# A change to a kernel

A Trainium2 kernel in raw Bass. Each change is traced through the code before it is run; then its result is given, and at the end why.

## The inputs

From the reference program:

~~~python
kernel_name = 'mk_vit_tower_cls_d1_tok_img256_r4_bac19c'
~~~

The reference program's inputs, by name, type and shape:

~~~text
x: float32 [8, 64, 128, 64]
cls_tok: float32 [1, 1, 64]
L0_tok_W: float32 [64, 1152]
L0_attn_WQ: float32 [64, 64]
L0_attn_WK: float32 [64, 64]
L0_attn_WV: float32 [64, 64]
L0_ffn_Wr: float32 [64, 8]
L0_ffn_br: float32 [8]
L0_ffn_W1: float32 [8, 64, 64]
L0_ffn_b1: float32 [8, 64]
L0_ffn_g1: float32 [8, 64]
L0_ffn_be1: float32 [8, 64]
L0_ffn_m1: float32 [8, 64]
L0_ffn_v1: float32 [8, 64]
L0_ffn_W2: float32 [8, 64, 64]
L0_ffn_b2: float32 [8, 64]
L0_ffn_g2: float32 [8, 64]
L0_ffn_be2: float32 [8, 64]
L0_ffn_m2: float32 [8, 64]
L0_ffn_v2: float32 [8, 64]
L0_ffn_Wo: float32 [8, 64, 64]
L0_ffn_bo: float32 [8, 64]
~~~

## The kernel

This version passes the check below. Parts that the changes do not touch are left out, as marked.

~~~python
from contextlib import ExitStack
import numpy as np
import concourse.bass as bass
from concourse import mybir
F32 = mybir.dt.float32
F32R = mybir.dt.float32r
ALU = mybir.AluOpType
ACT = mybir.ActivationFunctionType
AX = mybir.AxisListType.X
NB, C, T, V = 8, 64, 128, 64
D = 64
NTOK = 16
PATCH = 16
STEP = 8
S = V * NTOK
# ... lines 16 to 20 left out
NEXP, NPAIR = 8, 4
CH = 512
QG = 4
SCALE = 1.0 / np.sqrt(D)
# ... lines 25 to 36 left out
def tower(nc, x, cls_tok, tok_W, WQ, WK, WV, Wr, br, W1, b1, g1, be1, m1, v1,
# ... lines 38 to 45 left out
    with ctx:
# ... lines 47 to 49 left out
        WB = XW[:, 0:4096].rearrange("p (e s) -> p e s", e=NEXP)
# ... lines 51 to 58 left out
        bo2 = sb("bo2", [64, 2, D])
# ... lines 60 to 71 left out
        E2T = sb("E2T", [128, NB, CH])
        h1 = [h_.rearrange("p (c a s) -> p c a s", c=2, a=NPAIR)
              for h_ in (sb("h1", [128, 2 * NPAIR * CH])[:, :], X1[:, :])]
# ... lines 75 to 91 left out
        W1f = sb("W1f", [128, NEXP * D])
        W2f = sb("W2f", [128, NPAIR, D])
        Wof = sb("Wof", [128, NEXP, D])
        c2sel = sb("c2sel", [64, NEXP * 24])
        negc2 = sb("negc2", [128, NEXP])
        WrB = sb("WrB", [128, 2 * NEXP])
        brB = sb("brB", [128, NEXP])
# ... lines 99 to 102 left out
        s1, c1 = bn_s[:, 0, :], bn_c[:, 0, :]
# ... lines 104 to 114 left out
        gl9 = sb("gl9", [128, 9, NEXP])
        gw9 = sb("gw9", [128, 9, NEXP])
# ... lines 117 to 124 left out
        t2c = sb("t2c", [64, NEXP, 8])
# ... lines 126 to 134 left out
        wTc = EPs[0:NEXP, CH:CH + 128]
        e2tok = e232[:, :, :].rearrange("p (i c) d -> p c i d", c=2)
        O32 = [xc[:, QG * i:QG * i + QG, :] for i in range(2)]
        t2 = [[PT[1][:, e, :] for e in range(NEXP)],
              [(EPs[:, CH * e:CH * e + CH] if e < 4 else t2b[:, e - 4, :]) for e in range(NEXP)]]
# ... lines 140 to 142 left out
        MM = pb("MM", [128, 2 * CH])
        M0, M1 = MM[:, 0:CH], MM[:, CH:2 * CH]
        L1p = [[Sp[i][:, CH * c:CH * c + CH] for c in range(2)] for i in range(2)]
        L2p = [[PTp[0][:, :], PTp[1][:, :]], L1p[0]]
        yP = [[M0, M1], L1p[1]]
        Q0, Q1 = L1p[1]
        ld_first, ld_w0, ld_w, ld_ffn, ld_bn, st_cls = (
            sem(n) for n in "ld_first ld_w0 ld_w ld_ffn ld_bn st_cls".split())
# ... lines 151 to 154 left out
        y_ready, z_done, zt_ready, h_done = (
            sem(n) for n in "y_ready z_done zt_ready h_done".split())
# ... lines 157 to 167 left out
        a0_done, ot_done, pv_done, pvs_done, h2_done = (
            sem(n) for n in "a0_done ot_done pv_done pvs_done h2_done".split())
# ... lines 170 to 175 left out
        l1_ready, h1_done, l2_ready, t_done = (
            sem(n) for n in "l1_ready h1_done l2_ready t_done".split())
# ... lines 178 to 180 left out
        st_half = [sem(f"st_half{c}") for c in range(2)]
        once = {
            "pool_steps": """const_set const_set const_set const_set ag_z gwp_z bo_z wr_z u0_z pick_made pick_made c_var c_rstd bn_var bn_m bn_rstd bn_scale bn_ms bn_shift
                bn_c2z bn_diag bn_w2
                k_h1 k_h2 t_pvs k_var k_rstd t_varA t_rstdA t_varB t_rstdB c_t""".split(),
            "act_steps": """c_sq a_copied a_copied a_copied a_copied bn_Tc c_e0Tc
# ... lines 187 to 196 stand in the diff
        def nth(step, n):
            engine, = (steps for steps in once.values() if step in steps)
            return [0, *(place + 1 for place, name in enumerate(engine) if name == step)][max(n, 0)]
        def up_to_last(batches):
            return min(batches, NB) if isinstance(batches, int) else batches
        def at(value):
# ... lines 203 to 222 left out
        def _(sp):
# ... lines 224 to 241 left out
            for half in range(2):
                sp.dma_start(W1f[64 * half:64 * half + 64, :].rearrange("p (e h) -> p e h", e=NEXP),
                               W1.rearrange("e d h -> d e h")).then_inc(ld_ffn, 16)
            for half in range(2):
                sp.dma_start(W2f[64 * half:64 * half + 64, :, :],
                               W2.rearrange("(a s) h k -> s h a k", s=2)[half, :, :, :]).then_inc(ld_ffn, 16)
            for half in range(2):
                sp.dma_start(Wof[64 * half:64 * half + 64, :, :], Wo.rearrange("e h k -> h e k")).then_inc(ld_ffn, 16)
            sp.wait_ge(pool_steps, nth("wr_z", 1))
            for c in range(2):
                sp.dma_start(WrB[64 * c:64 * c + 64, NEXP * c:NEXP * c + NEXP], Wr).then_inc(ld_ffn, 16)
            for c in range(2):
                sp.dma_start(bo2[NEXP * c:NEXP * c + NEXP, c, :], bo).then_inc(ld_ffn, 16)
            sp.dma_start(brB[:, :], br.rearrange("(a e) -> a e", a=1).to_broadcast([128, NEXP])).then_inc(ld_ffn, 16)
            with sp.Fori(1, NB // 2) as j:
# ... lines 257 to 264 left out
            with sp.Fori(0, NB) as b:
# ... lines 266 to 271 left out
        def _(pool):
# ... lines 273 to 279 left out
            pool.memset(bo2[:, :, :], 0.0).then_inc(pool_steps, 1)
# ... lines 281 to 288 left out
            for r in range(2):
                rows = slice(64 * r, 64 * r + 64)
                pool.tensor_copy(pick[rows, :, :, :], eye2[rows, 0:2 * NEXP].rearrange("p (c a s) -> p a c s", c=2, s=2)[:, :, :, r]
# ... lines 292 to 294 left out
            pool.tensor_scalar(st[:, 2, 0:1], st[:, 1, 0:1], 1.0 / D, EPS_LN, ALU.mult, ALU.add).then_inc(pool_steps, 1)
# ... lines 296 to 299 left out
            pool.tensor_scalar(bn[:, 1, :, :], bn[:, 1, :, :], 1.0, EPS_BN, ALU.mult, ALU.add).then_inc(pool_steps, 1)
# ... lines 301 to 309 left out
            pool.tensor_tensor(bn_c[:, :, :], bn[:, 2, :, :], bn[:, 4, :, :], ALU.add).then_inc(pool_steps, 1)
            pool.wait_ge(pool_steps, nth("bn_shift", 1))
            pool.memset(c2sel[:, :], 0.0).then_inc(pool_steps, 1)
# ... lines 313 to 315 left out
            def ln1_rstd(b):
                pool.wait_ge(n1_ss, at(b + 1))
                pool.sem_inc(passed_pool)
                pool.tensor_scalar(st[:, 2, :], st[:, 1, :], 1.0 / D, EPS_LN, ALU.mult, ALU.add).then_inc(n1_var, 1)
# ... lines 320 to 328 left out
            def add_rest(b, g):
# ... lines 330 to 335 left out
                pool.tensor_tensor(hb, hb, pv[:, :, :], ALU.add).then_inc(pvs_done, 1)
# ... lines 337 to 340 left out
                pool.tensor_tensor(hb, hb, ot[:, :, :], ALU.add).then_inc(h2_done, 1)
            def ln2_rstd(b):
                pool.wait_ge(n2_ss, at(b + 1))
                pool.sem_inc(passed_pool)
                pool.tensor_scalar(st2[:, 2, :], st2[:, 1, :], 1.0 / D, EPS_LN, ALU.mult, ALU.add).then_inc(n2_var, 1)
# ... lines 346 to 348 left out
            def feat_sum(b):
# ... lines 350 to 353 left out
                pool.tensor_tensor(facc[:, :, :], facc[:, :, :], E2T[:, bass.ds(b, 1), :], ALU.add).then_inc(facc_done, 1)
# ... lines 355 to 357 left out
            pool.wait_ge(ld_ffn, 16 * 11)
# ... lines 359 to 361 left out
            def body(b, q, first=False, last=False):
                late, end = 1 if first else 0, 1 if last else 0
                for t in range(NT):
                    if t < NT - 1:
                        tri(b, t + 1)
                    elif not last:
                        tri(b + 1, 0)
                    if not first:
                        if t == 2 + end:
                            add_rest(b - 1, 1)
                        if t == 5:
                            ln2_rstd(b - 1)
                        if t == 7 and not last:
                            feat_sum(b - 1)
                    if not last:
                        if t == 1 + late:
                            ln1_rstd(b + 1)
                    if t == 6 + late:
                        add_rest(b, 0)
                    if t == 4 and last:
                        class_h()
            def class_h():
                pool.wait_ge(dve_steps, nth("k_a0", 1))
                pool.tensor_tensor(ccx[:, :], v0B[0:8, :], clsS[:, 6:7].to_broadcast([8, D]), ALU.mult).then_inc(pool_steps, 1)
                pool.wait_ge(pool_steps, nth("k_h1", 1))
                pool.tensor_tensor(h2c[:, :], ccx[:, :], c0B[0:8, :], ALU.add).then_inc(pool_steps, 1)
            def class_rstd():
                pool.wait_ge(dve_steps, nth("k_ss", 1))
                pool.tensor_scalar(clsS[:, 10:11], clsS[:, 9:10], 1.0 / D, EPS_LN, ALU.mult, ALU.add).then_inc(pool_steps, 1)
                pool.wait_ge(pool_steps, nth("k_var", 1))
                pool.tensor_tensor(clsS[:, 11:12], clsS[:, 10:11], cst[0:8, 8:9], ALU.pow).then_inc(pool_steps, 1)
            body(0, 0, first=True)
            with pool.Fori(0, NB // 2 - 1) as j:
                body(2 * j + 1, 1)
                body(2 * j + 2, 0)
            body(NB - 1, 1, last=True)
# ... lines 398 to 401 left out
            pool.tensor_tensor(last, last, pv[:, :, :], ALU.add).then_inc(pool_steps, 1)
            class_rstd()
            for name, half in (("A", slice(0, QG)), ("B", slice(QG, NT))):
                pool.wait_ge(dve_steps, nth("t_ss" + name, 1))
                pool.tensor_scalar(st2[:, 2, half], st2[:, 1, half], 1.0 / D, EPS_LN, ALU.mult, ALU.add).then_inc(pool_steps, 1)
                pool.wait_ge(pool_steps, nth("t_var" + name, 1))
                pool.tensor_tensor(st2[:, 3, half], st2[:, 2, half], cst[:, 8:8 + QG], ALU.pow).then_inc(pool_steps, 1)
            def resid(b, c):
                hb = Hb(b, QG * c, QG)
                pool.tensor_tensor(hb, hb, wob[:, QG * c:QG * c + QG, :], ALU.add).then_inc(hw_done, 1)
# ... lines 412 to 415 left out
            pool.tensor_tensor(h2c[:, :], h2c[:, :], wob[0:8, NT, :], ALU.add).then_inc(hw_done, 1)
            with pool.Fori(0, NB) as b:
# ... lines 418 to 420 left out
        def _(act):
# ... lines 422 to 434 left out
            act.wait_ge(pe_steps, nth("a_ready", 1))
            for i in range(2):
                copy(A32[:, i, :], M1[:, 0:D]).then_inc(act_steps, 1)
            copy(AT32[:, :], M1[0:64, D:2 * D]).then_inc(act_steps, 1)
            copy(WVT[:, :], M1[:, 2 * D:3 * D]).then_inc(act_steps, 1)
            def z_copy(b):
                act.wait_ge(y_ready, at(b + 1))
                act.wait_ge(zt_ready, at(b))
                copy(Zv, M0[:, :].rearrange("p (n v) -> p v n", n=NTOK)).then_inc(z_done, 1)
            def h_copy(b):
                act.wait_ge(zt_ready, at(b + 1))
                copy(Hb(b).rearrange("p (c i) d -> p c i d", c=2), M0[:, :].rearrange("p (i c d) -> p c i d", c=2, d=D))\
                    .then_inc(h_done, 1)
# ... lines 448 to 450 left out
            def et_copy(b, q):
                act.wait_ge(et_ready, at(b + 1))
                copy(eT[q][:, :], M1[:, :]).then_inc(et_done, 1)
# ... lines 454 to 457 left out
            def g_copy(b, q, first=False):
                act.wait_ge(g_ready, at(b + 1))
                if first:
                    copy(G[q][:, 0:CH], M1[:, :]).then_inc(g0_done, 1)
                copy(G[q][:, CH:S], PTp[0][:, :]).then_inc(g1_done, 1)
                if not first:
                    copy(G[q][:, 0:CH], M1[:, :]).then_inc(g0_done, 1)
            def expo(b, q, t):
# ... lines 466 to 468 left out
                act.activation(EP[:, t % 2, n:n + 128], Sp[t % 2][:, n:n + 128], ACT.Exp, bias=negm[q][:, t:t + 1],
                               scale=SCALE).then_inc(exp_done, 1)
                if t > 0:
                    act.activation(EP[:, t % 2, 0:n], Sp[t % 2][:, 0:n], ACT.Exp, bias=negm[q][:, t:t + 1],
                                   scale=SCALE).then_inc(left_done, 1)
# ... lines 474 to 481 left out
            def u_copy(b, g):
                act.wait_ge(u_ready, at(2 * b + g + 1))
                act.wait_ge(o_ready, at(2 * b + g - 1))
                if g == 0:
                    act.wait_ge(pool_steps, nth("u0_z", 1))
                    copy(U2[0][0:64, :], M1[0:64, :]).then_inc(u_done, 1)
                    copy(U2[0][64:128, 128:CH], M1[64:128, 128:CH]).then_inc(u_done, 1)
                else:
                    copy(U2[1][:, :], M1[:, :]).then_inc(u_done, 1)
            def class_exp(b, g):
                act.wait_ge(p0_arg, at(2 * b + g + 1))
                act.activation(pz[:, 1, :], pz[:, 0, :], ACT.Exp).then_inc(p0_exp, 1)
            def ln2_sq(b):
                act.wait_ge(n2_cent, at(b + 1))
                act.wait_ge(e2t_ready, at(b))
                act.activation(e232[:, :, :], xc2[:, :, :], ACT.Square).then_inc(n2_sq, 1)
# ... lines 498 to 506 stand in the diff
            h_copy(0)
            act.wait_ge(pe_steps, nth("c_e0T", 1))
            copy(e0T[:, :], M1[0:64, 3 * D:3 * D + 128]).then_inc(act_steps, 1)
            ln1_sq(0, 0)
            act.wait_ge(pe_steps, nth("bn_rows", 1))
            copy(s2B, Q0[:, 0:NPAIR * D]).then_inc(act_steps, 1)
            act.wait_ge(pool_steps, nth("bn_c2z", 1))
            for s, c2 in enumerate((Q0[:, 256:260], Q1[:, 256:260])):
                act.activation(negc2[:, s:NEXP:2], c2, ACT.Copy, scale=-1.0).then_inc(act_steps, 1)
            for s, c2 in enumerate((Q0[0:64, 256:260], Q1[0:64, 256:260])):
                copy(c2sel[:, 25 * s + 8::50], c2).then_inc(act_steps, 1)
            et_copy(0, 0)
            g_copy(0, 0, first=True)
            act.wait_ge(pe_steps, nth("c_vec", 1))
# ... lines 521 to 528 left out
            def body(b, q, first=False, last=False, y_next=True):
                late, end = 1 if first else 0, 1 if last else 0
                for t in range(NT):
                    if t > 0:
                        pt_copy(b, t - 1)
                    elif not first:
# ... lines 535 to 541 left out
                    if t == 7 and y_next:
# ... lines 543 to 547 left out
                    if t == 7 and y_next:
                        h_copy(b + 2)
                    if t == 0 and first:
                        h_copy(1)
                    if t == late and not last:
                        ln1_sq(b + 1, 1 - q)
                    if not first:
# ... lines 555 to 566 stand in the diff
                        if t == 7 and last:
                            class_exp(b, 1)
                            e2t_copy(b - 1, M0)
                        elif t == 7:
                            e2t_copy(b - 1, M1)
                    if t == 5:
# ... lines 573 to 578 stand in the diff
            def h1_half(b, p, c):
                act.wait_ge(l1_ready, at(8 * b + 2 * p + c + 1))
                act.wait_ge(l2_ready, at(8 * (b - 1) + 2 * p - 6))
                act.activation(h1[b % 2][:, c, p, :], L1p[p % 2][c], ACT.Relu, bias=c1[:, p:p + 1],
                               scale=s1[:, p:p + 1]).then_inc(h1_done, 1)
            def h1_pair(b, p):
                h1_half(b, p, 0)
                h1_half(b, p, 1)
            body(0, 0, first=True)
            with act.Fori(0, NB // 2 - 2) as j:
                body(2 * j + 1, 1)
                body(2 * j + 2, 0)
            body(NB - 3, 1)
            body(NB - 2, 0, y_next=False)
            body(NB - 1, 1, last=True, y_next=False)
            b = NB - 1
            def last_sq(name, half):
                act.wait_ge(dve_steps, nth("t_cent" + name, 1))
                act.activation(sq[:, half, :], xc2[:, half, :], ACT.Square).then_inc(act_steps, 1)
            act.wait_ge(pe_steps, nth("t_u46", 1))
            act.wait_ge(o_ready, 2 * NB - 2)
            copy(UT[:, 0:3 * 128], M1[:, 0:3 * 128]).then_inc(act_steps, 1)
            pt_copy(b, NT - 1)
# ... lines 602 to 624 stand in the diff
            def y_copy(b, c):
# ... lines 626 to 636 stand in the diff
                for n in range(6 + 4 * b, min(10 + 4 * b, NPAIR * NB)):
                    h1_pair(n // NPAIR, n % NPAIR)
            y_copy(NB - 1, 0)
            y_copy(NB - 1, 1)
        @block.vector
        def _(dve):
            dve.wait_ge(ld_first, 32)
            dve.tensor_tensor(eye2[:, :], ident[:, 0:D], ident[:, D:2 * D], ALU.add).then_inc(eye2_done, 1)
# ... lines 645 to 653 left out
            dve.tensor_scalar(c1B[:, :], c0B[:, :], st[:, 0, 0:1], None, ALU.add).then_inc(dve_steps, 1)
# ... lines 655 to 657 left out
            dve.tensor_tensor(Wef[:, 0:4, 0, :], sumE[:, 0:4, :], sumO[:, 0:4, :], ALU.add).then_inc(dve_steps, 1)
# ... lines 659 to 664 left out
            def ln1_centre(b):
                dve.wait_ge(h_done, at(b + 1))
# ... lines 667 to 671 left out
                dve.tensor_tensor(xc[:, :, :], Hb(b), bc(st[:, 0, :], D), ALU.add).then_inc(n1_cent, 1)
# ... lines 673 to 700 left out
            def class_arg(b, q, g):
                ts = slice(QG * g, QG * g + QG)
                dve.wait_ge(negm_done, at(8 * b + 4 * g + 4))
                dve.scalar_tensor_tensor(out=pz[:, 0, :], in0=sr[q][:, g:NT:2, 0], scalar=SCALE, in1=negm[q][:, ts],
                                         op0=ALU.mult, op1=ALU.add).then_inc(p0_arg, 1)
            def p0_rest(b, q, g):
# ... lines 707 to 712 left out
                dve.scalar_tensor_tensor(out=pz[:, 3, :], in0=rsum[q][:, ts], scalar=EPS_SUM, in1=pz[:, 2, :],
                                         op0=ALU.add, op1=ALU.add).then_inc(tot_done, 1)
# ... lines 715 to 719 left out
            def o_norm(b, g):
                dve.wait_ge(o_ready, at(2 * b + g + 1))
                dve.wait_ge(h2_done, at(2 * b + g))
                dve.tensor_tensor(ot[:, :, :], M1[:, 0:QG * D].rearrange("p (t d) -> p t d", d=D), bc(pz[:, 3, :], D),
                                  ALU.mult).then_inc(ot_done, 1)
            def ln2_centre(b):
# ... lines 726 to 731 left out
                dve.tensor_tensor(xc2[:, :, :], Hb(b), bc(st2[:, 0, :], D), ALU.add).then_inc(n2_cent, 1)
# ... lines 733 to 745 left out
            def class_max():
                dve.wait_ge(pe_steps, nth("k_r0T", 1))
                dve.reduce_max(clsS[:, 0:1], M0[0:8, 0:128], AX).then_inc(dve_steps, 1)
                dve.wait_ge(dve_steps, nth("k_max", 1))
                dve.tensor_scalar(clsS[:, 1:2], clsS[:, 0:1], w00[0:8, 0:1], -SCALE, ALU.max, ALU.mult).then_inc(dve_steps, 1)
                dve.wait_ge(dve_steps, nth("k_max2", 1))
                dve.scalar_tensor_tensor(out=clsS[:, 2:3], in0=w00[0:8, 0:1], scalar=SCALE, in1=clsS[:, 1:2],
                                         op0=ALU.mult, op1=ALU.add).then_inc(dve_steps, 1)
            def class_weight():
# ... lines 755 to 757 left out
                dve.wait_ge(dve_steps, nth("k_p0", 1))
                dve.tensor_scalar(clsS[:, 5:6], clsS[:, 4:5], EPS_SUM, None, ALU.add).then_inc(dve_steps, 1)
                dve.wait_ge(dve_steps, nth("k_tot", 1))
                dve.reciprocal(clsS[:, 5:6], clsS[:, 5:6]).then_inc(dve_steps, 1)
                dve.wait_ge(dve_steps, nth("k_rc", 1))
                dve.tensor_tensor(clsS[:, 6:7], clsS[:, 4:5], clsS[:, 5:6], ALU.mult).then_inc(dve_steps, 1)
            def class_centre():
                dve.wait_ge(pool_steps, nth("k_h2", 1))
                dve.reduce_sum(clsS[:, 7:8], h2c[:, :], AX).then_inc(dve_steps, 1)
                dve.wait_ge(dve_steps, nth("k_sum", 1))
                dve.tensor_scalar(clsS[:, 8:9], clsS[:, 7:8], -1.0 / D, None, ALU.mult).then_inc(dve_steps, 1)
                dve.wait_ge(dve_steps, nth("k_mean", 1))
                dve.tensor_scalar(ccx[:, :], h2c[:, :], clsS[:, 8:9], None, ALU.add).then_inc(dve_steps, 1)
# ... lines 771 to 777 stand in the diff
                        smax(b, q, t + 1)
# ... lines 779 to 788 stand in the diff
                        if t == late:
                            ln1_centre(b + 1)
                        if t == 1 + late:
                            ln1_ss(b + 1, 1 - q)
                        if t == 2 + late:
# ... lines 794 to 796 left out
                    if not first:
# ... lines 798 to 801 left out
                        if t == 2 + end:
                            o_norm(b - 1, 1)
                        if t == 3 + end:
                            ln2_centre(b - 1)
                        if t == 5 and not last:
                            ln2_ss(b - 1)
                    if t == 4:
# ... lines 809 to 814 stand in the diff
                        ln2_e(b - 1)
                    if last:
                        if t == 2:
                            class_max()
                        if t == 4:
                            class_weight()
                        if t == 5:
                            class_centre()
                            ln2_ss(b - 1)
                        if t == 6:
                            class_ss()
            body(0, 0, first=True)
            dve.wait_ge(act_steps, nth("c_vecc", 2))
            dve.wait_ge(dve_steps, nth("c_e0", 1))
# ... lines 829 to 838 stand in the diff
                dve.tensor_scalar(st2[:, 0, half], st2[:, 0, half], -1.0 / D, None, ALU.mult).then_inc(dve_steps, 1)
                dve.wait_ge(dve_steps, nth("t_mean" + name, 1))
                dve.tensor_tensor(xc2[:, half, :], Hb(b, half.start, QG), bc(st2[:, 0, half], D), ALU.add).then_inc(dve_steps, 1)
            def last_ss(name, half):
                dve.wait_ge(act_steps, nth("t_sq" + name, 1))
                dve.reduce_sum(st2[:, 1, half], sq[:, half, :], AX).then_inc(dve_steps, 1)
            def last_add(t, o):
                dve.scalar_tensor_tensor(out=H[:, b, D * t:D * t + D], in0=o, scalar=pz[:, 3, t - QG:t - QG + 1],
                                         in1=H[:, b, D * t:D * t + D], op0=ALU.mult, op1=ALU.add,
# ... lines 848 to 857 left out
            dve.wait_ge(pe_steps, nth("t_o46", 1))
            for t in range(QG, NT - 1):
                last_add(t, M1[:, D * (t - QG):D * (t - QG) + D])
# ... lines 861 to 863 left out
            dve.wait_ge(pe_steps, nth("t_o7", 1))
            last_add(NT - 1, M0[:, 128:128 + D])
# ... lines 866 to 870 left out
            dve.tensor_tensor(facc[:, 0, :], facc[:, 0, :], E2T[:, b - 1, :], ALU.add).then_inc(facc_done, 1)
            dve.wait_ge(e2t_ready, NB - 1)
            last_e(0, A).then_inc(dve_steps, 1)
            dve.wait_ge(pe_steps, nth("c_l1", 1))
            dve.tensor_tensor(h1c[:, :, :], PTp[1][:, 352:384].rearrange("p (a n) -> p a n", n=8), bc(s1, 8), ALU.mult).then_inc(dve_steps, 1)
            dve.wait_ge(dve_steps, nth("c_hs", 1))
            dve.tensor_tensor(h1c[:, :, :], h1c[:, :, :], bc(c1, 8), ALU.add).then_inc(dve_steps, 1)
# ... lines 878 to 880 left out
            dve.wait_ge(pe_steps, nth("q_lf", 1))
            dve.scalar_tensor_tensor(out=gl9[:, :, :], in0=M0[:, 0:72].rearrange("p (t e) -> p t e", e=NEXP), scalar=1.0 / NB,
                                     in1=bct(brB[:, :], 9), op0=ALU.mult, op1=ALU.add).then_inc(dve_steps, 1)
            dve.wait_ge(pe_steps, nth("c_l2", 1))
            for s in range(2):
                dve.tensor_tensor(t2c[:, s:NEXP:2, :], (PTp[s][0:64, 0:32]).rearrange("p (a n) -> p a n", n=8),
                                  bc(negc2[0:64, s:NEXP:2], 8), ALU.max).then_inc(dve_steps, 1)
            dve.wait_ge(pe_steps, nth("q_lg", 1))
            dve.wait_ge(dve_steps, nth("q_lga", 1))
            dve.scalar_tensor_tensor(out=gl9[:, 0:NT, :], in0=M0[:, 0:64].rearrange("p (t e) -> p t e", e=NEXP),
                                     scalar=1.0 / NB, in1=gl9[:, 0:NT, :], op0=ALU.mult, op1=ALU.add).then_inc(dve_steps, 1)
# ... lines 892 to 894 left out
            dve.tensor_tensor(gl9[:, :, :], gl9[:, :, :], bc(gs9[:, 0, :], NEXP), ALU.subtract).then_inc(dve_steps, 1)
# ... lines 896 to 900 left out
            for r in range(2):
                dve.tensor_tensor(gwp[:, :, r, 0:2 * NEXP].rearrange("p i (c e) -> p i c e", c=2),
                                  gl9[:, 0:NT, :].rearrange("p (i c) e -> p i c e", c=2),
                                  gs9[:, 2, 0:NT].rearrange("p (i c) -> p i c", c=2).unsqueeze(3).to_broadcast([128, QG, 2, NEXP]),
                                  ALU.mult).then_inc(dve_steps, 1)
            dve.tensor_tensor(gw9[:, NT:NT + 1, :], gl9[:, NT:NT + 1, :], bc(gs9[:, 2, NT:NT + 1], NEXP), ALU.mult).then_inc(dve_steps, 1)
            dve.wait_ge(pe_steps, nth("q_wT", 1))
            dve.tensor_copy(wT[:, 256:CH], M1[:, 0:256]).then_inc(dve_steps, 1)
# ... lines 909 to 915 left out
            def out_add(b, c):
# ... lines 917 to 920 left out
                dve.tensor_tensor(O32[c][:, :, :], y[:, :, 0, :], Hb(b, QG * c, QG), ALU.add).then_inc(oa_done, 1)
                dve.wait_ge(oa_done, at(2 * b + c + 1))
                dve.tensor_tensor(O32[c][:, :, :], y[:, :, 1, :], O32[c][:, :, :], ALU.add).then_inc(o_done, 1)
            dve.wait_ge(pe_steps, nth("q_wb", 1))
            dve.tensor_copy(wob[:, 0:NT, :].rearrange("p (c i) d -> p i c d", c=2), M0[:, :].rearrange("p (i c d) -> p i c d", c=2, d=D))
            dve.tensor_copy(wob[:, NT, :], M1[:, 0:D]).then_inc(dve_steps, 1)
            for p in range(NPAIR):
                dve.wait_ge(act_steps, nth("q_bcc", p + 1))
# ... lines 929 to 931 left out
            dve.tensor_tensor(Oc[:, :], M1[0:8, 192:192 + D], h2c[:, :], ALU.add).then_inc(oc_done, 1)
# ... lines 933 to 945 left out
        def _(pe):
            ON = dict(start=True, stop=True)
# ... lines 948 to 968 left out
            def y_part(b, n, j0):
                if n == 0 and j0 == 0:
                    pe.wait_ge(ld_xa[b], 32)
                    pe.wait_ge(h_done, at(b))
                if n == 0 and j0 == 8:
                    pe.wait_ge(ld_x[b], 32)
                for c in range(2):
                    vs = slice(32 * c, 32 * c + 32)
                    rows = slice(64 * c, 64 * c + 64)
                    if n < 4:
                        pe.matmul(M0[rows, 32 * j0:32 * j0 + 256], Wef[:, n, 0, :], X[b][:, j0:j0 + 8, n, vs],
                                  start=(n == 0), stop=False, skip_group_check=True)
                    else:
                        j1 = min(j0 + 9, 16)
                        pe.matmul(M0[rows, 32 * j0:32 * (j1 - 1)], Wef[:, n - 4, 1, :], X[b][:, j0 + 1:j1, n - 4, vs],
# ... lines 984 to 986 left out
            def y_pad(q):
                for c in range(2):
                    ins = pe.matmul(M0[64 * c:64 * c + 64, CH - 32:CH], Wef[64:128, 4, 1, :], X[q][64:128, 15, 3, 32 * c:32 * c + 32],
                                    start=False, stop=True, skip_group_check=True)
                return ins
            def y_piece(b, q, n):
                if n == 0:
                    pe.wait_ge(ld_x[q], at(16 * b + 32 - 16 * q))
                    pe.wait_ge(h_done, at(b))
                for c in range(2):
                    vs = slice(32 * c, 32 * c + 32)
                    if n < 4:
                        pe.matmul(M0[64 * c:64 * c + 64, :], Wef[:, n, 0, :], X[q][:, :, n, vs],
                                  start=(n == 0), stop=False, skip_group_check=True)
                    else:
                        pe.matmul(M0[64 * c:64 * c + 64, 0:CH - 32], Wef[:, n - 4, 1, :], X[q][:, 1:16, n - 4, vs],
# ... lines 1003 to 1005 left out
            def z_turn(b):
                pe.wait_ge(z_done, at(b + 1))
                for i in range(QG):
                    ins = pe.transpose(M0[:, 128 * i:128 * i + 128], Z[:, 128 * i:128 * i + 128], ident[:, :])
                ins.then_inc(zt_ready, 1)
            def e_turn(b, q):
                pe.wait_ge(e_done, at(b + 1))
                pe.wait_ge(ot_done, at(2 * (b - 1)))
                for i in range(QG):
                    ins = pe.transpose(M1[:, 128 * i:128 * i + 128], e32[q][:, 2 * i:2 * i + 2, :], ident[:, :])
                ins.then_inc(et_ready, 1)
            def g_pair(b, q, late=0):
                pe.wait_ge(et_done, at(b + 1))
                pe.wait_ge(pt_done, at(NCH * (b - 1) + 3 + 2 * late))
                for c in range(2):
                    rows = slice(64 * c, 64 * c + 64)
                    ins = pe.matmul((M1, PTp[0])[c][:, :], A32[rows, :, :], eT[q][rows, :], **ON)
                ins.then_inc(g_ready, 1)
            def sr_turn(b, q, late=0):
                pe.wait_ge(pt_done, at(NCH * (b - 1) + 4 + 2 * late))
                for i in range(QG):
                    ins = pe.matmul(PTp[1][:, 384 + 4 * i:388 + 4 * i], eT[q][:, 128 * i:128 * i + 128], agT[:, :], **ON)
                ins.then_inc(sr_ready, 1)
            def score(b, q, t):
# ... lines 1030 to 1035 left out
                for s in range(2):
                    for c in range(2):
                        rows = slice(64 * c, 64 * c + 64)
                        ins = pe.matmul(Sp[t % 2][64 * s:64 * s + 64, CH * c:CH * c + CH],
                                        G[q][rows, 128 * t + 64 * s:128 * t + 64 * s + 64], eT[q][rows, :], **ON)
# ... lines 1041 to 1055 left out
            def u_last(first, last, bank, c0):
                for k in range(QG + last + 1):
                    lo, hi = 128 * max(first, k - QG), 128 * last + 128
                    top = D if k % 4 in (1, 2) else 0
                    ins = pe.matmul(bank[top:top + D, c0 + lo - 128 * first:c0 + hi - 128 * first], e32[1][:, place(k), :],
# ... lines 1061 to 1063 left out
            def u_group(b, q, g, lo=0, hi=None):
# ... lines 1065 to 1073 left out
                for k in range(lo, hi):
# ... lines 1075 to 1077 left out
                    ins = pe.matmul(M1[half, q0:CH], e32[q][:, place(k), :], PT[g][:, k, q0:CH],
# ... lines 1079 to 1081 left out
            def o_group(b, g):
                pe.wait_ge(u_done, at(3 * b + g + 2))
                for i in range(QG):
                    ins = pe.matmul(M1[:, D * i:D * i + D], U2[g][:, 128 * i:128 * i + 128], WVT[:, :], **ON)
# ... lines 1086 to 1095 left out
            pe.matmul(M1[0:64, D:2 * D], qkv[:, 1, :], qkv[:, 0, :], **ON)
            for row in (0, 64):
                pe.matmul(M1[row:row + 64, 0:D], qkv[:, 0, :], qkv[:, 1, :], **ON)
                ins = pe.matmul(M1[row:row + 64, 2 * D:3 * D], qkv[:, 2, :], ident[0:64, 0:64], **ON)
# ... lines 1100 to 1104 left out
            pe.transpose(M1[:, 320:360], bnr[:, :], ident[0:40, 0:40]).then_inc(pe_steps, 1)
# ... lines 1106 to 1108 left out
            pe.transpose(M1[0:64, 3 * D:3 * D + 128], e0B[:, :], ident[:, :]).then_inc(pe_steps, 1)
# ... lines 1110 to 1112 left out
            for s in range(2):
                pe.matmul(Q0[64 * s:64 * s + 64, 0:NPAIR * D], onesf[:, 0:64],
                          dgs.rearrange("p (a n) -> p a n", a=NPAIR)[:, :, 64 * s:64 * s + 64], **ON)
            for c in range(2):
                for s in range(2):
                    rows = slice(64 * s, 64 * s + 64)
                    ins = pe.matmul((Q0, Q1)[s][64 * c:64 * c + 64, 256:260], ident[rows, rows], bn_c[rows, 1, :], **ON)
# ... lines 1120 to 1126 left out
            for c in range(2):
                pe.matmul(Q0[64 * c:64 * c + 64, 384:385], AT32[:, :], e0T[:, 0:1], **ON)
            pe.matmul(Q0[:, 385:386], A32[0:64, :, :], e0T[:, 0:1], **ON)
            pe.matmul(Q0[:, 0:D], e0T[:, :], AT32[:, :], **ON)
            pe.matmul(Q0[:, D:2 * D], e0T[:, :], A32[0:64, 0, :], **ON)
            pe.matmul(Q0[:, 2 * D:3 * D], e0T[:, :], WVT[0:64, :], **ON).then_inc(pe_steps, 1)
            score(0, 0, 0)
            pe.wait_ge(act_steps, nth("c_ag", 2))
            sr_turn(0, 0)
            pe.wait_ge(act_steps, nth("c_vecc", 2))
            score(0, 0, 1)
            for n in range(4, 8):
# ... lines 1139 to 1159 stand in the diff
                for t in range(NT):
                    if t < NT - 2:
                        score(b, q, t + 2)
                    if t == 0 and first:
                        z_turn(1)
                    if not last:
# ... lines 1166 to 1174 left out
                    if not first:
                        if t == 0:
                            u_group(b - 1, 1 - q, 1, 0, QG if last else 2 * QG)
                        if t == 1 + end:
# ... lines 1179 to 1181 left out
                    if y_next:
                        for n in ((), (0, 1), (2, 3), (4,), (5,), (6,), (7,), ())[t]:
                            y_piece(b + 2, q, n)
                        if t == 7:
                            z_turn(b + 2)
                    if t == 3 + late and not last:
                        g_pair(b + 1, 1 - q, late)
                    if t == 4 + late:
# ... lines 1190 to 1209 stand in the diff
                body(2 * j + 1, 1)
                body(2 * j + 2, 0)
            body(NB - 3, 1)
            body(NB - 2, 0, y_next=False)
            body(NB - 1, 1, last=True, y_next=False)
            b = NB - 1
            pe.wait_ge(pool_steps, nth("bn_w2", 1))
            def layer1(b, p):
# ... lines 1218 to 1225 stand in the diff
                        rows = slice(64 * c, 64 * c + 64)
                        ins = pe.matmul(L1p[p % 2][c][64 * s:64 * s + 64, :], W1f[rows, 128 * p + 64 * s:128 * p + 64 * s + 64],
                                        E2T[rows, b, :], **ON)
                        if s == 1:
                            ins.then_inc(l1_ready, 1)
            def layer2(b, p):
# ... lines 1232 to 1239 left out
                if (b, p) == (NB - 2, 3):
                    pe.wait_ge(h1_done, 8 * (NB - 1) + 6)
                pe.wait_ge(h1_done, at(8 * b + 2 * p + 2))
                for c in range(2):
                    for s in range(2):
                        rows = slice(64 * s, 64 * s + 64)
                        ins = pe.matmul(l2_bank(b, p)[s][64 * c:64 * c + 64, :], W2f[rows, p, :], h1[b % 2][rows, c, p, :], **ON)
                        if c == 1:
                            ins.then_inc(l2_ready, 1)
            def layer3(b, j):
# ... lines 1250 to 1254 left out
                elif j == 0:
                    pe.wait_ge(h1_done, 8 * NB)
                pe.wait_ge(t_done, at(8 * b + 2 * j + 2))
                for s in range(2):
                    for c in range(2):
                        rows = slice(64 * c, 64 * c + 64)
                        ins = pe.matmul(yP[b // (NB - 1)][c][64 * s:64 * s + 64, :], Wof[rows, 2 * j + s, :], t2[b % 2][2 * j + s][rows, :],
                                        start=(j == 0), stop=(j == NPAIR - 1), skip_group_check=True)
                ins.then_inc(l3_ready, 1)
            def turn_out(b, c):
                pe.wait_ge(y_done, at(2 * b + c + 1))
                for i in range(QG):
                    ins = pe.transpose(yP[b // (NB - 1)][c][:, 128 * i:128 * i + 128], yT[c][:, 128 * i:128 * i + 128], ident[:, :])
# ... lines 1268 to 1274 stand in the diff
                    rows = slice(64 * r, 64 * r + 64)
                    ins = pe.matmul(L1p[1 - i % 2][r], pick[rows, i, :, :], wT[rows, :], **ON)
                ins.then_inc(pe_steps, 1)
            pe.wait_ge(act_steps, nth("t_u46c", 1))
            for i in range(3):
                ins = pe.matmul(M1[:, D * i:D * i + D], UT[:, 128 * i:128 * i + 128], WVT[:, :], **ON)
            ins.then_inc(pe_steps, 1)
# ... lines 1282 to 1304 stand in the diff
                    rows = slice(64 * s, 64 * s + 64)
# ... lines 1306 to 1320 stand in the diff
            pe.wait_ge(dve_steps, nth("q_wc", 1))
            pe.transpose(M0[0:NEXP, 256:384], gw9[:, NT, :], ident[:, :]).then_inc(pe_steps, 1)
            pe.wait_ge(act_steps, nth("q_wTa", 1))
            pe.wait_ge(dve_steps, nth("q_wTd", 1))
            weight_rows(0)
            pe.wait_ge(act_steps, nth("q_wTc", 1))
            for i in range(QG):
                pe.matmul(M0[:, 128 * i:128 * i + 128], wT[0:64, 128 * i:128 * i + 128], bo2[:, :, :], **ON)
            pe.matmul(M1[:, 0:D], wTc[:, :], bo2[0:NEXP, 0, :], **ON).then_inc(pe_steps, 1)
            weight_rows(1)
            layer2(0, 1)
# ... lines 1332 to 1349 stand in the diff
                for n in range(first, min(first + count, NPAIR * NB)):
                    layer1(n // NPAIR, n % NPAIR)
            for b in range(1, NB):
                layer2(b, 0)
                layer3(b - 1, 2)
# ... lines 1355 to 1392 left out
~~~

## The check

Each version is built for the chip and then run in the instruction-level simulator with its race detector on. The run must end, and the outputs must be finite and agree with the reference within bounds. A version can fail by a data race, a semaphore race, a deadlock, NaN or inf, wrong values, a read of memory that it has not written, or a refusal by the build. The simulator fills memory that was never written with NaN and refuses most reads of bytes that still belong to an earlier tile. The race detector takes semaphore waits and drains, with what follows from them, as order. Queue order serves between TensorE's matmuls and transposes, except in the row-tile case below; on another engine it does not order a compute instruction's write after an earlier compute instruction's read, whatever the distance. It also counts as data races, when nothing orders them, two engines on one PSUM bank and 32-partition quadrant, reads included; two matmuls from different row tiles of one tiling mode into one bank and quadrant; and two Pool instructions in which different Q7 cores both read or both write the same 16 partitions, the cores being counted from each operand's start partition. A wait on an engine's compute instruction covers its earlier compute instructions. Most reads of SBUF or PSUM bytes last written under another tensor's name are refused, padding included.

## Change 1, to the kernel above

~~~diff
--- before.py
+++ after.py
@@ -187,10 +187,10 @@
                 bn_row bn_neg bn_neg bn_c2 bn_c2 c_ag c_ag c_vecc c_vecc
                 k_exp k_sq t_u46c t_sqA t_u7c k_eTc q_cmc t_sqB q_exp q_wTa q_wTc q_bcc q_bcc q_bcc q_bcc c_y""".split(),
             "dve_steps": """c_sum c_mean c_cent wef_done wef_done wef_done c_ss c_e0 c_w00p c_w00
-                bn_bo k_max k_max2 k_neg k_p0 k_tot k_rc k_a0 k_sum k_mean k_cent k_ss
+                bn_bo k_max k_max2 k_neg k_p0 k_tot k_rc k_a0 k_sum k_mean k_cent bn_bo k_ss
                 t_sumA t_meanA t_centA t_h46 t_h46 t_h46 t_ssA k_e2 t_h7 t_meanB t_centB t_ssB t_e c_hs c_ha c_h1
                 q_lga c_m c_m q_lgb q_mx q_sub q_sum q_rc q_w q_w q_wc q_wTd q_wbc""".split(),
-            "pe_steps": """a_ready bn_T c_e0T bn_rows c_vec q_bo q_bo k_r0T t_u46 t_o46 t_u7 k_eT t_o7 c_l1 q_lf c_l2 q_lg
+            "pe_steps": """a_ready bn_T c_e0T bn_rows c_vec q_bo k_r0T q_bo t_u46 t_o46 t_u7 k_eT t_o7 c_l1 q_lf c_l2 q_lg
                 q_wT q_bc q_wb q_bc q_bc q_bc c_l3 c_tr""".split(),
         }
         pool_steps, act_steps, dve_steps, pe_steps = (sem(engine) for engine in once)
@@ -498,9 +498,9 @@
             def e2t_copy(b, bank):
                 act.wait_ge(e2t_ready, at(b + 1))
                 copy(E2T[:, bass.ds(b, 1), :], bank[:, :].unsqueeze(1)).then_inc(e2t_done, 1)
-            def h1_first(c):
-                act.wait_ge(l1_ready, c + 1)
-                act.activation(h1[0][:, c, 0, :], M0, ACT.Relu, bias=c1[:, 0:1], scale=s1[:, 0:1]).then_inc(h1_done, 1)
+            def h1_first(p, c):
+                act.wait_ge(l1_ready, 2 * p + c + 1)
+                act.activation(h1[0][:, c, p, :], M0, ACT.Relu, bias=c1[:, p:p + 1], scale=s1[:, p:p + 1]).then_inc(h1_done, 1)
             z_copy(0)
             act.wait_ge(pe_steps, nth("bn_T", 1))
             copy(bn[:, :, :, :], M1[:, 320:360].rearrange("p (n l a) -> p n l a", n=5, l=2)).then_inc(act_steps, 1)
@@ -555,12 +555,12 @@
                         if t == 1:
                             class_exp(b - 1, 1)
                             u_copy(b - 1, 1)
-                        if t == 3 and last:
-                            h1_first(0)
+                        if t == 3 and not y_next:
+                            h1_first(end, 0)
                         if t == 4 + end:
                             ln2_sq(b - 1)
-                        if t == 4 and last:
-                            h1_first(1)
+                        if t == 4 and not y_next:
+                            h1_first(end, 1)
                         if t == 6 and last:
                             act.wait_ge(dve_steps, nth("k_cent", 1))
                             act.activation(e2c[:, :], ccx[:, :], ACT.Square).then_inc(act_steps, 1)
@@ -573,6 +573,8 @@
                         class_exp(b, 0)
                     if t == 5 + late:
                         u_copy(b, 0)
+                    if t in (5, 6) and last:
+                        h1_first(2, t - 5)
                     if t == 3 and last:
                         act.wait_ge(dve_steps, nth("k_neg", 1))
                         act.activation(clsS[:, 3:4], clsS[:, 2:3], ACT.Exp).then_inc(act_steps, 1)
@@ -602,23 +604,23 @@
             last_sq("A", slice(0, QG))
             act.wait_ge(pe_steps, nth("t_u7", 1))
             copy(UT[:, 3 * 128:CH], M0[:, 0:128]).then_inc(act_steps, 1)
-            h1_half(0, 1, 0)
+            h1_half(0, 3, 0)
             act.wait_ge(pe_steps, nth("k_eT", 1))
             copy(e2cT[:, :], PTp[0][0:64, 128:136]).then_inc(act_steps, 1)
             copy(f64[:, :], PTp[0][0:64, 144:272]).then_inc(act_steps, 1)
             last_sq("B", slice(QG, NT))
-            h1_half(0, 1, 1)
-            h1_pair(0, 2)
-            h1_pair(0, 3)
+            h1_half(0, 3, 1)
+            h1_pair(1, 0)
+            h1_pair(1, 1)
             e2t_copy(b, M1)
-            h1_pair(1, 0)
+            h1_pair(1, 2)
             act.wait_ge(dve_steps, nth("q_sub", 1))
             act.activation(gl9[:, :, :], gl9[:, :, :], ACT.Exp).then_inc(act_steps, 1)
-            h1_pair(1, 1)
+            h1_pair(1, 3)
             act.wait_ge(pe_steps, nth("q_wT", 1))
             copy(wT[:, 0:256], M0[:, 0:256]).then_inc(act_steps, 1)
             copy(wTc[:, :], M0[0:NEXP, 256:384]).then_inc(act_steps, 1)
-            h1_pair(1, 2)
+            h1_pair(2, 0)
             for i in range(NPAIR):
                 act.wait_ge(pe_steps, nth("q_bc", i + 1))
                 copy(WB[:, 2 * i:2 * i + 2, :], Sp[1 - i % 2][:, :].rearrange("p (e s) -> p e s", e=2)).then_inc(act_steps, 1)
@@ -626,11 +628,9 @@
                 act.wait_ge(l3_ready, at(4 * b + 4))
                 act.wait_ge(tr_ready, at(2 * b + c - 1))
                 copy(yT[c][:, :], yP[b // (NB - 1)][c]).then_inc(y_done, 1)
-            h1_pair(1, 3)
+            h1_pair(2, 1)
             act.wait_ge(pe_steps, nth("c_l3", 1))
             copy(yTc[:, :], M1[0:64, 128:136]).then_inc(act_steps, 1)
-            h1_pair(2, 0)
-            h1_pair(2, 1)
             for b in range(1, NB):
                 y_copy(b - 1, 0)
                 y_copy(b - 1, 1)
@@ -771,7 +771,7 @@
             def class_ss():
                 dve.wait_ge(act_steps, nth("k_sq", 1))
                 dve.reduce_sum(clsS[:, 9:10], e2c[:, :], AX).then_inc(dve_steps, 1)
-            def body(b, q, first=False, last=False):
+            def body(b, q, first=False, last=False, y_next=True):
                 late, end = 1 if first else 0, 1 if last else 0
                 for t in range(NT):
                     if t < NT - 1:
@@ -779,10 +779,6 @@
                     if t == 6 and last:
                         class_arg(b, q, 1)
                     mask(b, q, t)
-                    if t == 0 and last:
-                        dve.wait_ge(pe_steps, nth("q_bo", 2))
-                        dve.tensor_tensor(bo2[0:2 * NEXP, :, :], M0[0:2 * NEXP, 128:256].rearrange("p (c d) -> p c d", c=2),
-                                          bo2[0:2 * NEXP, :, :], ALU.add).then_inc(dve_steps, 1)
                     if t == NT - 1 and not last:
                         smax(b + 1, 1 - q, 0)
                     if not last:
@@ -809,6 +805,10 @@
                         class_arg(b, q, 0)
                     if t == 5:
                         p0_rest(b, q, 0)
+                    if t == 6 and not y_next:
+                        dve.wait_ge(pe_steps, nth("q_bo", 1 + end))
+                        dve.tensor_tensor(bo2[0:2 * NEXP, end, :], M1[0:2 * NEXP, 4 * D:5 * D], bo2[0:2 * NEXP, end, :],
+                                          ALU.add).then_inc(dve_steps, 1)
                     if t == 6 + late:
                         o_norm(b, 0)
                     if t == 6 and not first:
@@ -829,10 +829,12 @@
             dve.tensor_tensor(c1B[:, :], e0B[:, :], ag[:, 1, :], ALU.mult).then_inc(dve_steps, 1)
             dve.wait_ge(dve_steps, nth("c_w00p", 1))
             dve.reduce_sum(w00[:, :], c1B[:, :], AX).then_inc(dve_steps, 1)
-            with dve.Fori(0, NB // 2 - 1) as j:
+            with dve.Fori(0, NB // 2 - 2) as j:
                 body(2 * j + 1, 1)
                 body(2 * j + 2, 0)
-            body(NB - 1, 1, last=True)
+            body(NB - 3, 1)
+            body(NB - 2, 0, y_next=False)
+            body(NB - 1, 1, last=True, y_next=False)
             b = NB - 1
             p0_rest(b, 1, 1)
             def last_centre(name, half):
@@ -1139,21 +1141,23 @@
                 y_part(1, n, 8)
             def bias_rows(c):
                 pe.wait_ge(ld_ffn, 16 * 11)
-                pe.wait_ge(h_done, NB)
                 for e in range(NEXP):
                     k = 24 * e + 8 - 8 * c
-                    ins = pe.matmul(M0[0:2 * NEXP, 128 + D * c:128 + D * c + D], c2sel[:, k:k + 16], Wof[0:64, e, :],
+                    ins = pe.matmul(M1[0:2 * NEXP, 4 * D:5 * D], c2sel[:, k:k + 16], Wof[0:64, e, :],
                                     start=(e == 0), stop=(e == NEXP - 1))
                 ins.then_inc(pe_steps, 1)
-            def layer1_first(c):
-                if c == 0:
+            def layer1_first(p, c):
+                if p == 0 and c == 0:
+                    pe.wait_ge(ld_ffn, 16 * 11)
                     pe.wait_ge(e2t_done, 1)
+                    pe.wait_ge(h_done, NB)
+                else:
+                    pe.wait_ge(h1_done, 2 * p + c)
+                if p == 1 and c == 0:
                     pe.wait_ge(dve_steps, nth("k_max", 1))
-                else:
-                    pe.wait_ge(h1_done, 1)
                 rows = slice(64 * c, 64 * c + 64)
                 for s in range(2):
-                    ins = pe.matmul(M0[64 * s:64 * s + 64, :], W1f[rows, 64 * s:64 * s + 64], E2T[rows, 0, :], **ON)
+                    ins = pe.matmul(M0[64 * s:64 * s + 64, :], W1f[rows, 128 * p + 64 * s:128 * p + 64 * s + 64], E2T[rows, 0, :], **ON)
                 ins.then_inc(l1_ready, 1)
             def body(b, q, first=False, last=False, y_next=True):
                 late, end = 1 if first else 0, 1 if last else 0
@@ -1190,20 +1194,25 @@
                         u_group(b, q, 0)
                     if t == 7 and not first and not last:
                         pe.wait_ge(ot_done, at(2 * b + 1))
+                        if not y_next:
+                            pe.wait_ge(dve_steps, nth("bn_bo", 1))
                         e2_turn(b - 1, M1)
-                    if t in (2, 3) and not y_next and not last:
-                        bias_rows(t - 2)
-                    if t in (2, 3) and last:
-                        layer1_first(t - 2)
+                    if t in (2, 3) and not y_next:
+                        layer1_first(end, t - 2)
+                    if t == 5 and not y_next:
+                        bias_rows(end)
+                    if t in (4, 5) and last:
+                        layer1_first(2, t - 4)
                     if t == 6 and last:
-                        pe.wait_ge(h1_done, 2)
+                        pe.wait_ge(h1_done, 6)
                         e2_turn(b - 1, M0)
                         pe.wait_ge(pt_done, NCH * b + 10)
                         pe.wait_ge(ot_done, 2 * b + 1)
+                        pe.wait_ge(dve_steps, nth("bn_bo", 2))
                         u_last(0, 2, M1, 0)
                     if t == 1 and last:
                         pe.wait_ge(r0_done, at(NB))
-                        pe.wait_ge(dve_steps, nth("bn_bo", 1))
+                        pe.wait_ge(h1_done, 2)
                         pe.transpose(M0[0:8, 0:128], r0max[:, :], ident[:, :]).then_inc(pe_steps, 1)
             body(0, 0, first=True)
             with pe.Fori(0, NB // 2 - 2) as j:
@@ -1218,8 +1227,10 @@
                 pe.wait_ge(e2t_done, at(b + 1))
                 if b == 0 and p < 2:
                     pe.wait_ge(p_done, at(8 * NB - 1 + p))
-                if (b, p) in ((1, 3), (2, 0)):
-                    pe.wait_ge(act_steps, nth("q_bcc", 3 if p else 4))
+                if (b, p) == (2, 1):
+                    pe.wait_ge(act_steps, nth("q_bcc", 3))
+                if (b, p) == (2, 2):
+                    pe.wait_ge(act_steps, nth("q_bcc", 4))
                 pe.wait_ge(h1_done, at(8 * b + 2 * p - 2))
                 for s in range(2):
                     for c in range(2):
@@ -1268,7 +1279,7 @@
                 ins.then_inc(tr_ready, 1)
             def weight_rows(i):
                 if i < 2:
-                    pe.wait_ge(h1_done, 12 + 2 * i)
+                    pe.wait_ge(h1_done, 16 + 2 * i)
                 else:
                     pe.wait_ge(act_steps, nth("q_bcc", i - 1))
                 for r in range(2):
@@ -1282,23 +1293,23 @@
             pe.wait_ge(pt_done, NCH * NB)
             pe.wait_ge(e2t_done, NB - 1)
             u_last(3, 3, M0, 0)
-            layer1(0, 1)
+            layer1(0, 3)
             pe.wait_ge(dve_steps, nth("k_e2", 1))
             pe.transpose(PTp[0][0:64, 128:136], e2c[:, :], ident[0:8, 0:8])
             pe.matmul(PTp[0][0:64, 144:272], e2c[:, :], onesf[0:8, 0:128], **ON).then_inc(pe_steps, 1)
             pe.wait_ge(act_steps, nth("t_u7c", 1))
             pe.matmul(M0[:, 128:128 + D], UT[:, 3 * 128:CH], WVT[:, :], **ON).then_inc(pe_steps, 1)
-            layer1(0, 2)
+            layer1(1, 0)
             pe.wait_ge(act_steps, nth("q_cmc", 1))
             for p in range(NPAIR):
                 ins = pe.matmul(PTp[1][:, 352 + 8 * p:360 + 8 * p], W1f[0:64, 128 * p:128 * p + 128], e2cT[:, :], **ON)
             ins.then_inc(pe_steps, 1)
-            layer1(0, 3)
             pe.wait_ge(facc_done, NB)
             pe.wait_ge(dve_steps, nth("t_h7", 1))
             for i in range(QG):
                 pe.matmul(M0[:, 16 * i:16 * i + 16], facc[:, 0, 128 * i:128 * i + 128], WrB[:, :], **ON)
             pe.matmul(M0[:, 64:72], f64[:, :], WrB[0:64, 0:NEXP], **ON).then_inc(pe_steps, 1)
+            layer1(1, 1)
             pe.wait_ge(dve_steps, nth("c_h1", 1))
             for p in range(NPAIR):
                 for s in range(2):
@@ -1306,15 +1317,15 @@
                     ins = pe.matmul(PTp[s][0:64, 8 * p:8 * p + 8], W2f[rows, p, :], h1c[rows, p, :], **ON)
             ins.then_inc(pe_steps, 1)
             e2_turn(b, M1)
-            layer1(1, 0)
+            layer1(1, 2)
             pe.wait_ge(e2t_done, at(NB))
             pe.wait_ge(dve_steps, nth("q_lga", 1))
             for i in range(QG):
                 ins = pe.matmul(M0[:, 16 * i:16 * i + 16], E2T[:, b, 128 * i:128 * i + 128], WrB[:, :], **ON)
             ins.then_inc(pe_steps, 1)
             layer2(0, 0)
-            layer1(1, 1)
-            layer1(1, 2)
+            layer1(1, 3)
+            layer1(2, 0)
             pe.wait_ge(dve_steps, nth("q_w", 2))
             for i in range(QG):
                 pe.transpose((M0, M1)[i // 2][:, 128 * (i % 2):128 * (i % 2) + 128], gwp[:, i, :, :], ident[:, :])
@@ -1332,18 +1343,16 @@
             weight_rows(2)
             layer2(0, 2)
             weight_rows(3)
-            layer1(1, 3)
+            layer1(2, 1)
             pe.wait_ge(t_done, 4)
             pe.wait_ge(pool_steps, nth("c_t", 1))
             for e in range(NEXP):
                 ins = pe.matmul(M1[0:64, 128:136], Wof[0:64, e, :], t2c[:, e, :], start=(e == 0), stop=(e == NEXP - 1),
                                 skip_group_check=True)
             ins.then_inc(pe_steps, 1)
-            layer1(2, 0)
             layer2(0, 3)
             pe.wait_ge(act_steps, nth("c_y", 1))
             pe.transpose(M1[0:8, 192:192 + D], yTc[:, :], ident[0:64, 0:64]).then_inc(pe_steps, 1)
-            layer1(2, 1)
             layer3(0, 0)
             layer3(0, 1)
             def layer1_pairs(first, count):
~~~

### Trace

1. Hunks in order.
 - `once`: `dve_steps` moves from one `bn_bo` to two, the second between `k_cent` and `k_ss`. `pe_steps` goes from `q_bo q_bo k_r0T` to `q_bo k_r0T q_bo`.
 - ACT `h1_first(p, c)`: pairs 0, 1 and 2 of batch 0, read from M0.
 - ACT body: calls at t=3,4 of body 6 (p=0) and body 7 (p=1), and at t=5,6 of body 7 (p=2). The ACT tail shifts its h1 pairs.
 - DVE body: the `bo2` add is split per c, reading M1[0:16, 256:320] at t==6 of bodies 6 and 7. The loop is peeled.
 - PE: `bias_rows` moves to M1; `layer1_first(p, c)`; waits in body; tail `layer1` order; `weight_rows` thresholds 16+2i; q_bcc gates.

2. DVE order in `once` against the code. Body 6 has last=False, t=6: the first `bn_bo` add. Before it the list holds `c_w00`, done after body(0). In body 7, t=2 `class_max` gives k_max, k_max2, k_neg; t=4 `class_weight` gives k_p0, k_tot, k_rc, k_a0; t=5 `class_centre` gives k_sum, k_mean, k_cent. At t=6 the `bn_bo` block stands before `if last: ... if t == 6: class_ss()`, so bn_bo precedes k_ss. The list matches.

3. PE order. Body 6: t=5 `bias_rows(0)` gives the first q_bo. Body 7: t=1 k_r0T, t=5 `bias_rows(1)`, then t_u46 at t=6. In `pe_steps`: q_bo, k_r0T, q_bo, t_u46. This matches. In body 7, `bias_rows(end)` has end=1, and DVE waits `nth("q_bo", 2)`; body 6 waits 1. Consistent.

4. Shape and result of bias_rows. Before: `M0[0:16, 128+64c : +64]` with c2sel offset `24e+8-8c`. Now the same weights per c go to M1[0:16, 256:320], then to `bo2[0:16, end, :]`. For c=0, slice k=24e+8 to +16 has column 24e+8+j. c2sel is written at `25*s+8::50`, i.e. 25e+8 for expert e, so j=e, row e. For c=1, j=e+8. These match the `bo2[8c..., c, :]` layout. The old add covered both c; the split gives the same sums, on partitions 0-15.

5. Does M1 stay free for bias_rows at t=5? M1 cols 256:320 hold a whole-bank `first_mm` on quadrant 0. In body, M1 carries, among others, g_pair (t=3+late, only if not last), u_group(b,q,0) at `t == 4 + late`, o_group, e2_turn at t=7 (only if not first and not last). In body 6: u_group(6,·,0) is at t=4 or near the line `if t == 4 + late:` (its body is elided, followed by `u_group(b, q, 0)` under a partly shown condition). o_group(b,0) is elided, probably at t=5 or 6 after u_done. ACT `u_copy(b,0)` is at t=5+late and DVE `o_norm(b,0)` at t=6+late, reading M1[:, 0:256].
 Question: is bias_rows ordered against the reads and writes of M1? The start at e==0 clears has_written bits in quadrant 0 of M1, and its write must not coincide with ACT `u_copy` reading M1[0:64].

6. The printed order in one t: `if t == 4 + late:` (hidden lines 1190 on) ... `u_group(b, q, 0)`, then e2_turn at t 7, then layer1_first, then bias_rows at t==5. The diff context shows lines 1190-1193 just before "u_group(b, q, 0)"; in the hunk, line 1190 is `u_group(b, q, 0)` right after `if t == 4 + late:` at 1189. So u_group is at t=4 for bodies 6 and 7. The o_group(b,0) call is then in the elided 1166-1181 region, before `if y_next`. DVE's `o_norm(b,0)` at t=6 suggests that o_group(b,0) is issued at PE t=5, after u_group; in t=5 it would stand at lines 1166-1174 or 1179-1181. 1179-1181 follows `if t == 1 + end:`, which is for o_group(b-1,1).

7. If o_group(b,0) comes at t=5 ahead of bias_rows, its `pe.wait_ge(u_done, at(3 * b + g + 2))` covers u_copy's M1 reads, and bias_rows follows in PE order. If it is at 1166-1174 it sits inside `if not last:`, which would skip body 7, yet body 7's DVE does `o_norm(b, 0)` at t=6 without a `last` guard. Lines 1166-1174 are nine lines and may close that `if` first; a dedent to `if t == 5 + late: o_group(b, 0)` fits there. The o_group placement is not printed.

8. With o_group first: o_ready is posted by o_group, and DVE o_norm(b,0) reads M1[:, 0:256] after o_ready(2b+1). In DVE body at t=6 the order is the bn_bo block, then `if t == 6 + late: o_norm(b, 0)`. PE bias_rows writes M1 quadrant 0 after o_group; can DVE be reading M1 then? The only DVE M1 read after o_group is o_norm, issued after DVE has passed `wait_ge(pe_steps, nth("q_bo", 1+end))`. So o_norm starts after bias_rows is complete, and PE's bias write meets no DVE read. This explains the position ahead of o_norm.
 Does bias_rows's start flag disturb o_group data? It clears bits, not data, over cols 0:256; nothing accumulates on them later. Their values survive for o_norm.

9. Does the bank see another engine during bias_rows? ACT readers of M1 are u_copy(b,0), finished before o_group; et_copy and g_copy, earlier; and e2t_copy(b-1, M1) at t=7, which follows e2_turn. DVE's earlier reader is o_norm(b-1,1), finished long before through u_group's and e_turn's `ot_done` style waits. In body 6, g_pair(7) at t=3 writes M1, and u_group(6,0) at t=4 must wait for g0_done in hidden lines that existed before.

10. After bias_rows: in body 6, t=7 waits `ot_done` at 13 and bn_bo 1, then e2_turn(5, M1). DVE's bn_bo read is complete, so that write is safe. In body 7, t=6: waits h1_done 6, e2_turn(6, M0), ot_done 15, bn_bo 2, then u_last into M1. All DVE M1 reads are closed. Does body 6 e_turn at t between 5 and 7 write M1? e_turn(b+1) must precede g_pair at t=3, so it is earlier; e_turn for b+2 belongs to body 7 and does not exist.

11. Deadlock check around t=6, body 7. PE t=6 needs h1_done 6: h1_first(2,1), issued by ACT at t=6. ACT order in body 7: t=5 class_exp(7,0), u_copy(7,0), h1_first(2,0); t=6 e2c Square (waits k_cent, DVE t=5), then h1_first(2,1). In body 7, `ln2_sq` is at t=5 (4+end), needing n2_cent from DVE t=4. pt_copy at t=5,6 needs PE transposes hidden. PE layer1_first(2,1) at t=5 waits h1_done 5, i.e. h1_first(2,0) on ACT t=5, which follows u_copy(7,0), needing u_ready from PE t=4. ACT's u_copy also needs `o_ready` at(2b-1+0)=13... 2*7+0-1=13: o_group(6,0). Fine. PE within t=5: layer1_first(2,1) comes after bias_rows(1), both after o_group. class_exp(7,0) on ACT t=5 needs p0_arg from DVE t=4 (`class_arg(b,q,0)`).
 DVE t=4: o_norm(6,1) at t=3, ln2_centre at t=4, class_arg, class_weight (k_exp: ACT t=3). Then DVE t=5 class_centre waits pool k_h2; Pool class_h at t=4 waits k_a0. Then `ln2_ss` waits n2_sq from ACT t=5, before class_exp there. No loop.
 DVE t=6 waits q_bo 2: PE t=5 bias_rows(1), needing only earlier work. ACT e2c Square at t=6 needs k_cent at DVE t=5. No loop.

12. k_max chain in body 7: PE t=1 waits h1_done 2 (body 6's h1_first(0,1), ACT t=4 of body 6), writes M0. DVE t=2 class_max reads M0. PE t=2 layer1_first(1,0) waits h1_done 2 and k_max 1. Then (1,1) waits 3, (2,0) waits 4, (2,1) waits 5. Matched counts: p=0,c=1 waits 1. ACT waits l1_ready 2p+c+1.

13. M0 in body 6 before layer1_first(0,0) at t=2: h_done NB=8. Body 5 is y_next with b+2=7, z_turn(7) and ACT h_copy(7) at t=7 of body 5. So ACT's M0 read is done, and PE t=2 follows. `e2t_done 1` is met by batch 0's copy in body 1. c1/s1 on ACT: set in setup by Pool (bn_shift), which ACT must have ordered; the former h1_first relied on the same, and body 6 is only one body earlier. Race detection takes semaphores; ACT `wait_ge(pool_steps, nth("bn_c2z", 1))` follows bn_shift in list order, which closes this.

14. h1[0] is private storage `sb("h1")`; columns c,p disjoint. W1f for p=1,2: `ld_ffn` 176 waited. bo2 read at tail via q_wTd on dve_steps, later than bn_bo. `bo2` add against DMA and memset: DVE reads bo2 after q_bo, and PE's wait on ld_ffn 16*11 precedes it. X1 (h1[1]) reuse: h1_half(1,·) moved earlier in ACT tail; X1 read last by y_piece(7), completed before h_done 8. WB aliases XW, unchanged.

15. Tail numbering. h1_first gives 6 incs, l1_ready 6. PE layer1: (0,3),(1,0),(1,1),(1,2),(1,3),(2,0),(2,1), matching ACT. layer1(0,3) waits h1_done 4 and uses L1p[1]=Sp[1]. The old first user layer1(0,1) had p<2 with `p_done` at(8NB-1+p)=64; now for b=0, p=3 the branch `b == 0 and p < 2` is dead: no p_done wait. layer1(1,0) writes Sp[0], also with no p_done wait, since b==1.

16. Question: what orders PE's writes to Sp[1] after the last reader of Sp[1]? Its last user is tile 7 of batch 7: scores, mask by DVE, expo by ACT. Previously the wait was p_done 64 for p=1, and p=0 was never called through layer1 in the old tail (first layer1(1,0), after). So old layer1(0,2) on Sp[0] had no p_done either but followed 64. In the new code before layer1(0,3): `pe.wait_ge(pt_done, NCH * NB)`, i.e. all PT copies of batch 7 done by ACT (pt_copy). The last pt_copy(7,7) copies PE transposes of EP, which PE issued after the exps (and p_done) in its own wait; the transposes of t=7 read the DVE- or ACT-finished P tile. PE itself must wait on p_done for that tile before transposing it, so 64 is already covered. Also h1_half order on ACT: ACT's exp readers precede pt_copy in ACT order, and `pt_done` covers them. DVE's smax read precedes negm, which exp waits; mask's read is covered by p_done. Closed.

17. L1p banks in sequence: (0,3) Sp1; (1,0) Sp0, waits h1_done 8*1+0-2=6; (1,1) Sp1, waits 8, so h1(0,3) done; (1,2) Sp0 waits 10; (1,3) Sp1 waits 12; (2,0) Sp0 waits 14; weight_rows(0) Sp[1] waits 16, covering (1,3); weight_rows(1) Sp[0] waits 18, covering (2,0), and ACT issues h1_pair(2,0) before the q_bcc copies. weight_rows(2) waits q_bcc 1, (3) q_bcc 2 on Sp0. layer1(2,1) on Sp1 waits q_bcc 3, weight_rows(2) copy. ACT h1_pair(2,1) follows all q_bcc. layer1(2,2) Sp0 waits q_bcc 4. Correct.

18. h1 overwrite: `h1_half` for b=2, p waits l2_ready at(8+2p-6): (2,0) waits l2_ready 2, layer2(0,0), issued by PE before layer1(1,3). Good. (2,1) waits 4: layer2(0,1), issued by PE after weight_rows(1). ACT (2,1) comes after q_bcc 4; PE order reaches layer2(0,1) independent of it. layer2(0,2), weight_rows(3), then layer1(2,1). The banks of layer2(0,0), (0,2) and (0,3) are PTp, those of layer2(0,1) M0 and M1; `h1_done` waits are low.
 l1_ready ACT order: ACT copy of e2t(7,M1) follows h1_pair(1,1); PE layer1(1,1) comes after facc_done and t_h7. facc_done 8 comes from DVE's facc add, which waits on facc_done and `e2t_done`; not on ACT's h1(1,1). last_sq("B") precedes. DVE t_ssB waits it. Then PE c_h1: DVE c_h1 after t_e, after t_ssB: ACT reached without (1,1). e2_turn(7) then ACT e2t. No cycle. `layer1_pairs(first, count)` call is hidden; ACT's `range(6 + 4 * b, ...)` starts at 10 for b=1, i.e. (2,2), matching the tail end at (2,1).
 ACT c_y copy after h1_pair(2,1): PE c_l3 follows layer1(2,1), with `t_done 4` from layer2(0,1). layer2(0,3) follows. Safe; M1 c_l3 unaffected.

19. e2_turn(6, M0) waits h1_done 6 covering M0's ACT reads; class_max covered by k_max. Forecast: the change holds. The riskiest access is `bias_rows` in M1 beside o_group's output; DVE's `q_bo` wait ahead of `o_norm` closes it for DVE, and o_group's `u_done` wait for ACT, with o_group's call line unprinted.

Verdict before the run: it passes the check (chance of passing: 77 in 100).

### Result

The version passed the check. It also gave the right result on a Trainium2 chip.

## Why change 1 passed

A near version failed with a data race:

~~~text
PsumBankConflict: PSUM bank conflict (core 0): DVE READ(MM) and the earlier PE WRITE(MM) both use PSUM bank 7, partitions 0-31, and nothing orders them: the earlier instruction is PE instruction #951 and engine DVE is only synchronized with PE instructions through #943.
Prior Instruction I-4053 :  PE Matmult out=[dt.float32@MM_set+768:[[1024, 16], [1, 64]]] in=[dt.float32@Wof_set+448:[[512, 64], [1, 64]], dt.float32@c2sel_set+176:[[192, 64], [1, 16]]] start_tensor_calc=False stop_tensor_calc=True tile_size=(64, 32) tile_position=(0, 0)  update:S[pe_steps]++1
[cut]
~~~

From that version to this one:

~~~diff
--- before.py
+++ after.py
@@ -806,10 +806,10 @@
                     if t == 5:
                         p0_rest(b, q, 0)
-                    if t == 6 + late:
-                        o_norm(b, 0)
                     if t == 6 and not y_next:
                         dve.wait_ge(pe_steps, nth("q_bo", 1 + end))
                         dve.tensor_tensor(bo2[0:2 * NEXP, end, :], M1[0:2 * NEXP, 4 * D:5 * D], bo2[0:2 * NEXP, end, :],
                                           ALU.add).then_inc(dve_steps, 1)
+                    if t == 6 + late:
+                        o_norm(b, 0)
                     if t == 6 and not first:
                         ln2_e(b - 1)
~~~

The riskiest move is `bias_rows`, which now writes `M1[0:2 * NEXP, 4 * D:5 * D]`, columns 256 to 319. `o_norm(b, 0)` reads columns 0 to 255 of the same bank on DVE. Disjoint columns do not help: by the PSUM page two engines must be kept apart by bank and quadrant, and the check counts such a pair as a race.

In this version DVE executes `dve.wait_ge(pe_steps, nth("q_bo", 1 + end))` before `o_norm`, so it starts only after the last bias matmul. The start flag clears written bits, not data, so the columns that `o_norm` needs survive.

The near version called `o_norm` first. Its message names a PE write to `MM_set+768`, which is M1 column 256, with weights at `c2sel_set+176`. Since 24·7+8 = 176, this is the last matmul of `bias_rows(0)`, in body 6. DVE was synchronized only through #943, and #951 is eight later, the eight experts' matmuls; the wait on `o_ready` therefore likely ended just before them. The read is likely `o_norm(6, 0)`. The kernel before the change put these rows in M0, with its own `q_bo` wait.

At t=7 `pe.wait_ge(ot_done, at(2 * b + 1))` and the new wait on `bn_bo` hold `e2_turn` until both DVE reads finish.

The trace in hindsight. The forecast was right. Step 8 decided it, naming the `q_bo` wait ahead of `o_norm`; the near version's message confirms that hazard.

Step 8 is false in "The only DVE M1 read after o_group is o_norm": the `bo2` add reads M1 too, safely behind `q_bo`. Step 9's list "ACT readers of M1 are" omits `u_copy(b - 1, 1)` at t=1. Step 6 is wrong that lines 1190-1193 stand before `u_group(b, q, 0)`: that call is itself old line 1190, as the step then says.

Steps 6 and 7 guessed where `o_group` is called. The gap of eight between #943 and #951 makes it likely that it comes directly before `bias_rows(0)`. Step 16 rested on unprinted waits before the transposes for the score banks; the pass settles that in the simulator. The recounted thresholds (`h1_done` 6, 8, 10, 12, 14, 16, 18; `l2_ready` 2 and 4) hold.

To carry over. When a matmul is moved into a PSUM bank whose earlier result another engine has yet to read, check that this reader waits for the new matmul, or the matmul for the reader, by bank and quadrant even if the columns differ.
